# A change to a kernel

A Trainium2 kernel in raw Bass. Each change is traced through the code before it is run; then its result is given, and at the end why.

## The inputs

From the reference program:

~~~python
kernel_name = 'mk_adj_ffn_d2_adj_r2_8d6247'
~~~

The reference program's inputs, by name, type and shape:

~~~text
x: float32 [2048, 128]
adj: float32 [2048, 2048]
L0_gnn_w: float32 [128, 128]
L0_ffn_gate_w: float32 [128, 16]
L0_ffn_gate_b: float32 [16]
L0_ffn_w1: float32 [16, 128, 256]
L0_ffn_b1: float32 [16, 256]
L0_ffn_w2: float32 [16, 256, 128]
L0_ffn_b2: float32 [16, 128]
L0_ffn_gamma: float32 [128]
L0_ffn_beta: float32 [128]
L1_gnn_W_proj: float32 [128, 128]
L1_gnn_b_proj: float32 [128]
L1_gnn_W_gcn: float32 [128, 128]
L1_gnn_b_gcn: float32 [128]
L1_ffn_gate_w: float32 [128, 16]
L1_ffn_gate_b: float32 [16]
L1_ffn_w1: float32 [16, 128, 256]
L1_ffn_w2: float32 [16, 128, 256]
L1_ffn_w3: float32 [16, 256, 128]
~~~

## The kernel

This version passes the check below. Parts that the changes do not touch are left out, as marked.

~~~python
import concourse.bass as bass
from concourse import mybir
from contextlib import ExitStack
class Count:
    def __init__(self, engine, sem):
        self.engine, self.sem, self.n = engine, sem, 0
    def inc(self, instruction):
        instruction.then_inc(self.sem, 1)
        self.n += 1
    def wait(self):
        self.engine.wait_ge(self.sem, self.n)
def gnn_moe_gnn_moe_kernel(
    nc: bass.Bass,
    x: bass.AP,
    adj: bass.AP,
    L0_gnn_w: bass.AP,
    L0_ffn_gate_w: bass.AP,
    L0_ffn_gate_b: bass.AP,
    L0_ffn_w1: bass.AP,
    L0_ffn_b1: bass.AP,
    L0_ffn_w2: bass.AP,
    L0_ffn_b2: bass.AP,
# ... lines 23 to 34 left out
):
    f32, bf16 = mybir.dt.float32, mybir.dt.bfloat16
    i32, u32 = mybir.dt.int32, mybir.dt.uint32
    ALU = mybir.AluOpType
    ACT = mybir.ActivationFunctionType
    ENG = mybir.EngineType
    AX = mybir.AxisListType.X
    P = 128
    N, D = x.shape
    E, _, F = L0_ffn_w1.shape
    NT = N // P
    GT = 4
    NG = NT // GT
    GW = GT * P
    UNITS = [(0, 4), (4, 4), (8, 4), (12, 2), (14, 2)]
    NU = len(UNITS)
    MIXED = [(0, 2), (2, 2), (4, 4), (8, 4), (12, 4)]
    NM = len(MIXED)
    K = 2
    TOP = 350
    EPS = 1e-5
    C = K * GT
    RUN = N + P
    SLOTS = (K * N + E * (P - 1)) // P
    MAIN = K * N // P + E // 2 + 2
    RING = 4
    FH = F // P
    ROW = D + 2
    NOBODY = float(2 ** 20)
    LEAD = 8
    UP, DOWN = 2, 4
    FILTER_FROM, FILTER_TO = DOWN, MAIN
    WIDE_UNITS, CHUNKS = 3, 3 * NT
    EARLY = CHUNKS - (FILTER_TO - FILTER_FROM)
    ctx = ExitStack()
    with ctx:
        def sb(name, shape, dt=f32):
            return ctx.enter_context(nc.sbuf_tensor(name, shape, dt))
        def sem(name):
            return ctx.enter_context(nc.semaphore(name))
# ... lines 75 to 79 left out
        xres = sb("xres", [P, NT, D])
        xagg = sb("xagg", [P, NT, D])
# ... lines 82 to 88 left out
        ident = sb("ident", [P, P])
# ... lines 90 to 108 left out
        b1T = sb("b1T", [P, FH, E])
        deg = sb("deg", [P, NT])
        dis = sb("dis", [P, NT])
# ... lines 112 to 116 left out
        neg_half = sb("neg_half", [P, GT])
# ... lines 118 to 120 left out
        rstd = sb("rstd", [P, NT])
        shift = sb("shift", [P, NT])
# ... lines 123 to 155 left out
        b1_rows = slot_flat[0:E, 0:F]
# ... lines 157 to 160 left out
        EC = E * C
        def per_unit(u):
            n = UNITS[u][1]
            c = K * n
            ec = E * c
            flat = scratch[:, 128:192].bitcast(bf16)[:, 0:ec]
            return (n, c, ec, scratch[:, 0:n * E].rearrange("p (t e) -> p t e", t=n),
                    scratch[:, 64:64 + 8 * n].rearrange("p (t n) -> p t n", t=n),
                    scratch[:, 96:96 + 8 * n].bitcast(u32).rearrange("p (t n) -> p t n", t=n),
                    flat, flat.rearrange("p (e k t) -> p e k t", e=E, k=K))
# ... lines 171 to 177 left out
        bank = [ctx.enter_context(nc.psum_tensor(f"bank{n}", [P, 512], f32)) for n in range(8)]
        dispatched = nc.dram_tensor("dispatched", (E * RUN, ROW), f32, kind="Internal").ap()
        expert_out = nc.dram_tensor("expert_out", (K * N, D), f32, kind="Internal").ap()
        def pair(name):
            return [sem(f"{name}{l}") for l in range(2)]
        x_in = sem("x_in")
        small_in = sem("small_in")
# ... lines 185 to 191 left out
        b1_turned = sem("b1_turned")
        b1_ready = sem("b1_ready")
        adj_turned = sem("adj_turned")
        adjT_dve = sem("adjT_dve")
        adjT_act = sem("adjT_act")
        deg_ready = sem("deg_ready")
# ... lines 198 to 267 left out
        SMALL_LOADS = 13
        block = ctx.enter_context(nc.Block())
        def dve_blocks(t):
            return 2 - t % 2
        def dve_evicted(t):
            return sum(dve_blocks(r) for r in range(t))
        def routing_bank(u):
            return bank[(0, 1, 2, 1, 3)[u]]
        def sum_bank(u):
            return bank[(0, 1, 2, 3, 0)[u]][:, 0:UNITS[u][1] * P]
        def load_runs(engine, kind, l, experts):
            engine.wait_ge(consts, 1)
            engine.wait_ge(runs_known[l], 1)
            _, run_ends = nc.values_load_multi_w_load_instructions(
                run_end[0:1, experts[0]:experts[-1] + 1], engines=[kind], min_val=0, max_val=E * RUN - P,
                skip_runtime_bounds_check_because="an expert has at most N tokens of its run's N + P rows")
            for run_at in run_ends:
                engine.dma_start(dispatched[bass.ds(run_at, P), :], fill_rows[:]).then_inc(filled[l], 16)
        def piece(k):
            j, c = divmod(k, WIDE_UNITS)
            return adjT[:, j, c * GW:(c + 1) * GW]
        def late_piece(j):
            return adjT[:, j, WIDE_UNITS * GW:N]
        def window(table, kind, s, lo, hi, largest):
            _, values = nc.values_load_multi_w_load_instructions(
                table[0:1, bass.ds(s + (LEAD + lo), hi - lo)], engines=[kind], min_val=0, max_val=largest,
                skip_runtime_bounds_check_because="the vector engine clamps the tables' entries")
            return values
        def all_slots(table, kind, largest):
            half = MAIN // 2
            return window(table, kind, 0, 0, half, largest) + window(table, kind, half, 0, MAIN - half, largest)
        def run_slots(step, depth, held=None):
            for s in range(MAIN + depth):
                step(s, s, s, s // RING, s % RING, held)
        def live(lo, hi, back):
            return lo - back >= 0 and hi - back < MAIN
        def rounds(i, h, back):
            return i + (h - back) // RING, (h - back) % RING
        def is_beyond(engine):
            return engine.value_load(beyond[0:1, 0:1], min_val=0, max_val=1)
        def free_count(k, more):
            return k + 1 if len(more) == 1 else k + 1 + more[0]
        def beyond_main(engine, more, step):
            with engine.If(more[-1] > 0):
                with engine.Fori(MAIN, SLOTS) as s:
                    step(s, s - MAIN if len(more) == 1 else s - MAIN + more[0] * (SLOTS - MAIN))
        @block.sync
        def _(sp):
            more, exceeded = [], []
            for r in range(RING):
                sp.dma_start(nat[:, r, :], adj[r * P:(r + 1) * P, :]).then_inc(nat_in[r], 16)
                if r == 0:
                    sp.dma_start(xres[:], x.rearrange("(t p) d -> p t d", p=P)).then_inc(x_in, 16)
            with sp.Fori(1, NT // RING) as i:
                for r in range(RING):
                    sp.wait_ge(adj_turned, (i * RING + r - RING + 1) * GT)
                    sp.wait_ge(deg_ready, i * RING + r - RING + 1)
                    sp.wait_ge(nnz_ready, i * RING + r - RING + 1)
                    sp.dma_start(nat[:, r, :], adj[bass.ds((i * RING + r) * P, P), :]).then_inc(nat_in[r], 16)
# ... lines 327 to 335 left out
            ]:
                sp.dma_start(dst, src).then_inc(small_in, 16)
            sp.wait_ge(adj_turned, NT * GT)
            sp.wait_ge(deg_ready, NT)
            sp.wait_ge(nnz_ready, NT)
            sp.dma_start(w2_0, L0_ffn_w2.rearrange("e (h p) d -> p e h d", p=P)).then_inc(down_w_in[0], 16)
            def slots(l):
                load_runs(sp, ENG.SP, l, range(0, E // 2))
                def step(s, lo, hi, i, h, rows):
                    if live(lo, hi, 0):
                        if lo >= RING:
                            sp.wait_ge(row_turned[l], s - RING + 1)
                            sp.wait_ge(early_ready[l], s - RING + 1)
                        if isinstance(s, int) and s == 0:
                            sp.wait_ge(filled[l], 16 * E)
                            sp.wait_ge(scattered[l], 16 * K * NT)
                        sp.dma_start(slot_in[:, h, :],
                                     dispatched[bass.ds(rows[s], P), :]).then_inc(row_in[l][h], 16)
# ... lines 354 to 360 left out
                def one_more(s, k):
                    sp.wait_ge(x_free, free_count(k, more))
                    row, = window(slot_row, ENG.SP, s, 0, 1, E * RUN - P)
                    expert, = window(slot_expert, ENG.SP, s, 0, 1, E - 1)
                    sp.dma_start(slot_in[:, 0, :], dispatched[bass.ds(row, P), :]).then_inc(x_row_in, 16)
                    w = L0_ffn_w1.rearrange("e d f -> d e f") if l == 0 else w12_1.rearrange("p e w f -> p e (w f)")
                    sp.dma_start(up_w[l][:, 0:1, :], w[:, bass.ds(expert, 1), :]).then_inc(x_up_w_in, 16)
# ... lines 368 to 387 left out
            for g in range(NG):
                sp.wait_ge(combined[1], g + 1)
                sp.dma_start(out[g * GW:(g + 1) * GW, :].rearrange("(t p) d -> p t d", p=P),
                             xres[:, g * GT:(g + 1) * GT, :]).then_inc(stored, 16)
            sp.wait_ge(stored, 16 * NG)
        @block.gpsimd
        def _(pool):
            more = []
            G = nc.gpsimd
# ... lines 397 to 409 left out
            ]:
                steps.inc(ins)
            steps.wait()
            for ins in [
                G.affine_select(out=ident[:], in_=ident[:], compare_op=ALU.is_equal, fill=0.0,
# ... lines 415 to 425 left out
            ]:
                steps.inc(ins)
            steps.wait()
            G.memset(flag[:], 0).then_inc(consts, 1)
            def send_tokens(l):
                for u, (t0, n) in enumerate(UNITS):
                    pool.wait_ge(routed[l], u + 1)
                    for t in range(t0, t0 + n):
                        for k in range(K):
                            G.indirect_dma_start(
                                out=dispatched, out_offset=bass.IndirectOffsetOnAxis(ap=pos[:, k, t:t + 1], axis=0),
                                in_=xmoe[:, t, :], in_offset=None).then_inc(scattered[l], 16)
            last_row = pool.to_reg(K * N - 1)
            def return_rows(l):
                pool.wait_ge(slots_known[l], 1)
                def step(s, lo, hi, i, h, _):
                    if live(lo, hi, 0):
                        pool.wait_ge(early_ready[l], s + 1)
                        pool.wait_ge(out_ready[l], s + 1)
                        G.indirect_dma_start(
                            out=expert_out, out_offset=bass.IndirectOffsetOnAxis(ap=early[:, s:s + 1], axis=0),
                            in_=slot_out[:, h, :], in_offset=None, bounds_check=last_row,
                            oob_is_err=False).then_inc(row_out[l][h], 16)
                def carry(cell, signal):
                    G.tensor_tensor(carrier[:, cell:cell + 1], fill_rows[:, 0:1], fill_rows[:, 0:1],
                                    ALU.add).then_inc(signal, 1)
                def one_more(s, k):
                    pool.wait_ge(x_free, free_count(k, more))
                    pool.wait_ge(x_early, k + 1)
                    G.tensor_tensor(dest[:, 0:1], early[:, bass.ds(s, 1)], fill_rows[:, 0:1].bitcast(i32),
                                    ALU.add).then_inc(x_dest, 1)
                    pool.wait_ge(x_dest, k + 1)
                    pool.wait_ge(x_out_ready, k + 1)
                    carry(0, x_may_send)
                    G.indirect_dma_start(
                        out=expert_out, out_offset=bass.IndirectOffsetOnAxis(ap=dest[:, 0:1], axis=0),
                        in_=slot_out[:, 0, :], in_offset=None, bounds_check=last_row,
                        oob_is_err=False).then_inc(x_row_out, 16)
                    pool.wait_ge(x_may_send, k + 1)
                    pool.wait_ge(x_row_out, 16 * (k + 1))
                    carry(1, x_free)
                more.append(is_beyond(pool))
                run_slots(step, 0)
                with pool.If(more[-1] > 0):
                    for h in range(RING):
                        pool.wait_ge(row_out[l][h], 16 * len(range(h, MAIN, RING)))
                    carry(1, x_free)
                beyond_main(pool, more, one_more)
                with pool.If(more[-1] > 0):
                    done = SLOTS - MAIN
                    pool.wait_ge(x_free, free_count(done if l == 0 else more[0] * done + done, more))
                    carry(0, x_finished[l])
            def scale_and_shift(t0, n, signal):
                r, v = rstd[:, t0:t0 + n], shift[:, t0:t0 + n]
                steps.inc(G.tensor_scalar(v, mv[:, t0:t0 + n, 1], EPS, None, ALU.add))
                steps.wait()
                steps.inc(G.tensor_tensor(r, v, neg_half[:, 0:n], ALU.pow))
                steps.wait()
                steps.inc(G.tensor_tensor(v, mv[:, t0:t0 + n, 0], r, ALU.mult))
                steps.wait()
                G.tensor_scalar(v, v, -1.0, None, ALU.mult).then_inc(signal, 1)
            for g in range(NG):
                r, d, m = (a[:, g * GT:(g + 1) * GT] for a in (rstd, dis, shift))
                pool.wait_ge(input_stats_ready, g + 1)
                steps.inc(G.tensor_scalar(m, mv[:, g * GT:(g + 1) * GT, 1], EPS, None, ALU.add))
                steps.wait()
                steps.inc(G.tensor_tensor(r, m, neg_half[:], ALU.pow))
                pool.wait_ge(deg_ready, (g + 1) * GT)
                steps.inc(G.tensor_scalar(d, deg[:, g * GT:(g + 1) * GT], 1.0, None, ALU.add))
                steps.wait()
                steps.inc(G.tensor_tensor(d, d, neg_half[:], ALU.pow))
                steps.wait()
                steps.inc(G.tensor_tensor(r, r, d, ALU.mult))
                steps.wait()
                steps.inc(G.tensor_tensor(m, mv[:, g * GT:(g + 1) * GT, 0], r, ALU.mult))
                steps.wait()
                G.tensor_scalar(m, m, -1.0, None, ALU.mult).then_inc(xs_scale, 1)
                pool.wait_ge(xs_scale, g + 1)
                for t in range(g * GT, (g + 1) * GT):
                    last = G.tensor_scalar(xagg[:, t, :], xres[:, t, :], rstd[:, t:t + 1], shift[:, t:t + 1],
                                           ALU.mult, ALU.add)
                last.then_inc(xs_ready, 1)
            def unit_scales(l):
                for u in (0, 1):
                    pool.wait_ge(unit_stats, 2 * l + u + 1)
                    scale_and_shift(UNITS[u][0], UNITS[u][1], stats_ready[l])
            unit_scales(0)
            send_tokens(0)
            return_rows(0)
            pool.wait_ge(xn_ready[0], 3)
            pool.wait_ge(xn_small, 2)
            for t0, n in MIXED:
                xg = xres[:, t0:t0 + n, :]
                steps.inc(G.tensor_tensor(xg, xg, beta[:, :].unsqueeze(1).to_broadcast([P, n, D]), ALU.add))
            steps.wait()
            for m, (t0, n) in enumerate(MIXED):
                pool.wait_ge(mix_stats, m + 1)
                r, v = rstd[:, t0:t0 + n], shift[:, t0:t0 + n]
                steps.inc(G.tensor_scalar(v, mv[:, t0:t0 + n, 1], EPS, None, ALU.add))
                steps.wait()
                G.tensor_tensor(r, v, neg_half[:, 0:n], ALU.pow).then_inc(mix_scale, 1)
                pool.wait_ge(mix_scale, m + 1)
                pool.wait_ge(xn1_stats, m + 1)
                scale_and_shift(t0, n, xn1_scale)
            unit_scales(1)
            send_tokens(1)
            return_rows(1)
        @block.scalar
        def _(act):
            more = []
            for t in range(NT):
                act.wait_ge(nat_in[t % RING], (t // RING + 1) * 16)
                nc.scalar.activation(junkA, nat[:, t % RING, :], ACT.Copy,
                                     accum_out=deg[:, t:t + 1]).then_inc(deg_ready, 1)
                for q in range(dve_blocks(t), GT):
                    act.wait_ge(adj_turned, t * GT + q + 1)
                    nc.scalar.copy(adjT[:, q * GT:(q + 1) * GT, t * P:(t + 1) * P],
                                   bank[4 + q][:, :].rearrange("p (a b) -> p a b", a=GT)).then_inc(adjT_act, 1)
                act.wait_ge(deg_ready, t + 1)
            def aggregated_out(l, u):
                source, copy = sum_bank(u), wide[:, u % 2, 0:UNITS[u][1] * P]
                act.wait_ge(agg_done[l], u + 1)
                if u >= 2:
                    act.wait_ge(z_done[l], u - 1)
                if l == 0:
                    nc.scalar.copy(copy, source).then_inc(agg_out[l], 1)
                else:
                    nc.scalar.activation(copy, source, ACT.Relu, bias=gcn_b[:, 0:1]).then_inc(agg_out[l], 1)
            def elu_halves(u):
                t0, n = UNITS[u]
                act.wait_ge(z_done[0], u + 1)
                if u >= 1:
                    act.wait_ge(elu_used, 2 * u)
                z = bank[4 + u % 2]
                for t in range(n):
                    scale = dis[:, t0 + t:t0 + t + 1]
                    nc.scalar.activation(tmpA[:, t * P:(t + 1) * P], z[:, t * P:(t + 1) * P], ACT.Relu, scale=scale)
                    last = nc.scalar.activation(tmpB[:, t * P:(t + 1) * P], z[:, t * P:(t + 1) * P], ACT.Exp,
                                                scale=scale)
                last.then_inc(elu_parts, 1)
            def tokens_out(l, u):
                t0, n = UNITS[u]
                act.wait_ge(stats_ready[l], u + 1)
                for t in range(t0, t0 + n):
                    last = nc.scalar.activation(xmoe[:, t, 0:D], xres[:, t, :], ACT.Identity,
                                                bias=shift[:, t:t + 1], scale=rstd[:, t:t + 1])
                last.then_inc(xn_ready[l], 1)
            def xnT_out(l, u):
                n = UNITS[u][1]
                act.wait_ge(xn_turned[l], u + 1)
                if u >= 2:
                    act.wait_ge(logits_done[l], u - 1)
                nc.scalar.copy(xnT[u % 2][:, 0:n * P], bank[6 + u % 2][:, 0:n * P]).then_inc(xnT_ready[l], 1)
            def gap_exponent(l):
                act.wait_ge(gap_ready[l], NU)
                nc.scalar.activation(gap[:], gap[:], ACT.Exp).then_inc(gap_exp[l], 1)
                load_runs(act, ENG.Activation, l, range(E // 2, E))
            def filter_piece(k, a):
                act.wait_ge(squared, k + 1)
                nc.scalar.activation(a, a, ACT.Tanh).then_inc(filtered, 1)
# ... lines 586 to 604 left out
            def gatesT_out(g):
                act.wait_ge(gates_turned, g + 1)
                if g >= 2:
                    act.wait_ge(bias_done, g - 1)
                nc.scalar.copy(gatesT[g % 2], bank[4 + g % 2][0:E, :]).then_inc(gatesT_ready, 1)
            def up_weights(l, i, h, expert):
                w = L0_ffn_w1.rearrange("e d f -> d e f") if l == 0 else w12_1.rearrange("p e w f -> p e (w f)")
                act.dma_start(up_w[l][:, h:h + 1, :], w[:, bass.ds(expert, 1), :]).then_inc(up_w_in[l][h], 16)
            def first_up_weights(l):
                half = MAIN // 2
                held = window(slot_expert, ENG.Activation, 0, 0, half, E - 1)
                for s in range(UP):
                    up_weights(l, 0, s, held[s])
                return held + window(slot_expert, ENG.Activation, half, 0, MAIN - half, E - 1)
            def row_to_send(s, lo, i, h):
                ri, rh = rounds(i, h, DOWN)
                act.wait_ge(down_done[1], s - DOWN + 1)
                if lo - DOWN >= RING:
                    act.wait_ge(row_out[1][rh], 16 * ri)
                nc.scalar.copy(slot_out[:, rh, :], bank[6 + (h - DOWN) % 2][:, 0:D]).then_inc(out_ready[1], 1)
# ... lines 625 to 639 left out
            fl = act.value_load(flag[0:1, 0:1], min_val=0, max_val=N)
            act.wait_ge(b1_ready, 1)
            more.append(is_beyond(act))
            held = first_up_weights(0)
            run_slots(step0, DOWN, held)
            def one_more0(s, k):
                expert, = window(slot_expert, ENG.Activation, s, 0, 1, E - 1)
                act.wait_ge(x_up_done, k + 1)
                for f in range(FH):
                    last = nc.scalar.activation(hidT[:, 0, f * P:(f + 1) * P], bank[2][:, f * P:(f + 1) * P],
                                                ACT.Relu, bias=b1T[:, f, bass.ds(expert, 1)])
                last.then_inc(x_hidT_ready, 1)
# ... lines 652 to 664 left out
            def next_tokens(m):
                t0, n = MIXED[m]
                act.wait_ge(xn1_scale, m + 1)
                for t in range(t0, t0 + n):
                    last = nc.scalar.activation(xagg[:, t, :], xres[:, t, :], ACT.Identity,
                                                bias=shift[:, t:t + 1], scale=rstd[:, t:t + 1])
                last.then_inc(xn1_ready, 1)
            def next_turned(m):
                n = MIXED[m][1]
                act.wait_ge(xn1_turned, m + 1)
                nc.scalar.copy(wide[:, 0, 0:n * P], bank[4][:, 0:n * P]).then_inc(xn1T_ready, 1)
            def next_hidden(m):
                n = MIXED[m][1]
                act.wait_ge(proj_done, m + 1)
                nc.scalar.activation(wide[:, 1, 0:n * P], bank[5][:, 0:n * P], ACT.Tanh,
                                     bias=proj_b[:, 0:1]).then_inc(h2_ready, 1)
            def next_features(m):
                t0, n = MIXED[m]
                act.wait_ge(feat_done, m + 1)
                nc.scalar.copy(xagg[:, t0:t0 + n, :],
                               bank[6][:, 0:n * P].rearrange("p (a b) -> p a b", a=n)).then_inc(feat_ready, 1)
            def late_filter(first, end):
                for j in range(first, end):
                    filter_piece(CHUNKS + j, late_piece(j))
# ... lines 689 to 722 left out
            def step1(s, lo, hi, i, h, experts):
                if live(lo, hi, DOWN):
                    row_to_send(s, lo, i, h)
                if live(lo, hi, UP):
                    b = (h - UP) % 2
                    act.wait_ge(up_done[1], s - UP + 1)
                    if lo - UP >= 2:
                        act.wait_ge(hidT_ready[1], s - UP - 1)
                    nc.scalar.activation(silu[:, b, :], bank[2 + b][:, 0:F], ACT.Silu).then_inc(silu_ready, 1)
                if live(lo, hi, -UP):
                    up_weights(1, *rounds(i, h, -UP), experts[s + UP])
# ... lines 734 to 738 left out
            def one_more1(s, k):
                act.wait_ge(x_up_done, k + 1)
                nc.scalar.activation(silu[:, 0, :], bank[2][:, 0:F], ACT.Silu).then_inc(x_silu, 1)
                act.wait_ge(x_down_done, k + 1)
                nc.scalar.copy(slot_out[:, 0, :], bank[6][:, 0:D]).then_inc(x_out_ready, 1)
            beyond_main(act, more, one_more1)
        @block.vector
        def _(dve):
            more = []
            V = nc.vector
            steps = Count(dve, dve_step)
            def run(ins):
                steps.inc(ins)
                steps.wait()
            def rsqrt(y, v, add, n=GT):
                root_v, root_t = root_v4[:, 0:n], root_t4[:, 0:n]
                run(V.tensor_scalar(root_v, v, add, None, ALU.add))
                run(V.tensor_scalar(y.bitcast(i32), root_v.bitcast(i32), -0.5, float(0x5F3759DF),
                                    ALU.mult, ALU.add))
                for _ in range(3):
                    run(V.tensor_tensor(root_t, y, y, ALU.mult))
                    run(V.scalar_tensor_tensor(out=root_t, in0=root_t, scalar=-0.5, in1=root_v,
                                               op0=ALU.mult, op1=ALU.mult))
                    run(V.scalar_tensor_tensor(out=y, in0=root_t, scalar=1.5, in1=y,
                                               op0=ALU.add, op1=ALU.mult))
            signalled = {}
            def layer_stats(src, t0, signal=None, n=GT):
                for t in range(n):
                    steps.inc(V.bn_stats(stats[:, t, :], src[:, t0 + t, :]))
                steps.wait()
                for t in range(n):
                    last = V.bn_aggr(mv[:, t0 + t, :], stats[:, t, :])
                    if signal is None or t < n - 1:
                        steps.inc(last)
                    else:
                        last.then_inc(signal, 1)
                steps.wait()
                if signal is not None:
                    signalled[signal] = signalled.get(signal, 0) + 1
                    dve.wait_ge(signal, signalled[signal])
            for g in range(NG):
                for r in range(RING):
                    t = g * RING + r
                    dve.wait_ge(nat_in[r], (g + 1) * 16)
                    V.tensor_scalar(junkV, nat[:, r, :], 0.0, 0.0, ALU.is_gt, ALU.add,
                                    accum_out=nnz[:, t:t + 1]).then_inc(nnz_ready, 1)
                    for q in range(dve_blocks(t)):
                        dve.wait_ge(adj_turned, t * GT + q + 1)
                        V.tensor_copy(adjT[:, q * GT:(q + 1) * GT, t * P:(t + 1) * P],
                                      bank[4 + q][:, :].rearrange("p (a b) -> p a b", a=GT)).then_inc(adjT_dve, 1)
                    dve.wait_ge(nnz_ready, t + 1)
                    if t == 0:
                        dve.wait_ge(x_in, 16)
                        layer_stats(xres, 0, input_stats_ready)
                if g < NG - 1:
                    layer_stats(xres, (g + 1) * GT, input_stats_ready)
            run(V.tensor_scalar(over[:], nnz[:], float(TOP), None, ALU.is_gt))
            steps.inc(V.tensor_reduce(over_any[:], over[:], AX, ALU.max))
            dve.wait_ge(b1_turned, 1)
            V.tensor_copy(b1T[:, :, :], bank[4][:, 0:FH * E].rearrange("p (f e) -> p f e", f=FH)).then_inc(b1_ready, 1)
            def residual(l, u):
                t0, n = UNITS[u]
                xg = xres[:, t0:t0 + n, :]
                z = bank[4 + u % 2][:, 0:n * P].rearrange("p (t d) -> p t d", t=n)
                if l == 1:
                    dve.wait_ge(z_done[l], u + 1)
                    V.tensor_tensor(xg, z, xg, ALU.add).then_inc(z_used, 1)
                    dve.wait_ge(z_used, u + 1)
                    return
                relu, exp = tmpA[:, 0:n * P], tmpB[:, 0:n * P]
                dve.wait_ge(elu_parts, u + 1)
                V.scalar_tensor_tensor(out=relu, in0=exp, scalar=1.0, in1=relu, op0=ALU.min,
                                       op1=ALU.add).then_inc(elu_used, 1)
                dve.wait_ge(elu_used, 2 * u + 1)
                V.scalar_tensor_tensor(out=xg, in0=relu.rearrange("p (t d) -> p t d", t=n), scalar=-1.0, in1=xg,
                                       op0=ALU.add, op1=ALU.add).then_inc(elu_used, 1)
                dve.wait_ge(elu_used, 2 * u + 2)
            def statistics(l, u):
                t0, n = UNITS[u]
                if u < 2:
                    layer_stats(xres, t0, unit_stats, n)
                    return
                layer_stats(xres, t0, None, n)
                rsqrt(rstd[:, t0:t0 + n], mv[:, t0:t0 + n, 1], EPS, n)
                dve.wait_ge(stats_ready[l], u)
                V.scalar_tensor_tensor(out=shift[:, t0:t0 + n], in0=mv[:, t0:t0 + n, 0], scalar=-1.0,
                                       in1=rstd[:, t0:t0 + n], op0=ALU.mult,
                                       op1=ALU.mult).then_inc(stats_ready[l], 1)
            def small_tokens(l, u):
                t0, n = UNITS[u]
                dve.wait_ge(stats_ready[l], u + 1)
                for t in range(t0, t0 + n):
                    last = V.tensor_scalar(xmoe[:, t, 0:D], xres[:, t, :], rstd[:, t:t + 1], shift[:, t:t + 1],
                                           ALU.mult, ALU.add)
                last.then_inc(xn_small, 1)
            def gate_unit(l, u):
# ... lines 835 to 839 left out
                for t in range(n):
                    steps.inc(V.max(out=top[:, t, :], in_=logits[:, t, :]))
                steps.wait()
                for t in range(n):
                    steps.inc(V.max_index(out=topi[:, t, :], in_max=top[:, t, :], in_values=logits[:, t, :]))
                steps.wait()
                steps.inc(V.tensor_copy(chosen[:, :, t0:t0 + n], topi[:, :, 0:K].rearrange("p t k -> p k t")))
                steps.wait()
                for k in range(K):
                    V.tensor_tensor(onehot[:, :, k, :], iota_e[:, :].unsqueeze(2).to_broadcast([P, E, n]),
# ... lines 850 to 876 left out
            def plan_slots(l):
# ... lines 878 to 897 left out
                steps.inc(V.tensor_scalar(se_f[:], bank[5][:, 0:SLOTS], float(E - 1), None, ALU.min))
                steps.wait()
                V.tensor_scalar(slot_expert[0:1, LEAD:LEAD + SLOTS], bank[5][0:1, 0:SLOTS], float(E - 1), None,
                                ALU.min).then_inc(slots_known[l], 1)
            def token_weights(l):
                dve.wait_ge(gap_exp[l], 1)
                run(V.tensor_scalar(wsum[:], gap[:], 1.0, None, ALU.add))
                run(V.reciprocal(wk[:, 0, :], wsum[:]))
                run(V.tensor_tensor(wk[:, 1, :], wk[:, 0, :], gap[:], ALU.mult))
                steps.inc(V.tensor_tensor(swap[:, 0, :], chosen[:, 0, :], chosen[:, 1, :], ALU.is_gt))
                steps.inc(V.tensor_tensor(swap[:, 1, :], chosen[:, 0, :], chosen[:, 1, :], ALU.is_le))
                steps.wait()
                for k in range(K):
                    run(V.tensor_tensor(wsum[:], swap[:, 1 - k, :], wk[:, 0, :], ALU.mult))
                    run(V.tensor_tensor(wrow[:, k, :], swap[:, k, :], wk[:, 1, :], ALU.mult))
                    run(V.tensor_tensor(wrow[:, k, :], wrow[:, k, :], wsum[:], ALU.add))
            def square_piece(a):
                V.scalar_tensor_tensor(out=a, in0=a, scalar=0.0, in1=a, op0=ALU.max,
                                       op1=ALU.mult).then_inc(squared, 1)
            def combine(l, g, t0, n, acc):
                dve.wait_ge(tok_in[l][g], 16)
                for k in range(K):
# ... lines 920 to 927 left out
                    if k == 0:
                        steps.wait()
                steps.wait()
                dve.wait_ge(combined[l], g + 1)
            run(V.tensor_copy(base[:], base0[:]))
# ... lines 933 to 968 left out
            def bias_in(g):
                dve.wait_ge(bias_done, g + 1)
                steps.inc(V.tensor_tensor(xagg[:, g * GT:(g + 1) * GT, :],
                                          bank[g][:, :].rearrange("p (t d) -> p t d", t=GT),
                                          xmoe[:, g * GT:(g + 1) * GT, 0:D], ALU.add))
            def row_to_send(s, lo, i, h):
                ri, rh = rounds(i, h, DOWN)
                dve.wait_ge(down_done[0], s - DOWN + 1)
                if lo - DOWN >= RING:
                    dve.wait_ge(row_out[0][rh], 16 * ri)
                V.tensor_copy(slot_out[:, rh, :], bank[6 + (h - DOWN) % 2][:, 0:D]).then_inc(out_ready[0], 1)
            def row_arrived(l, s, lo, i, h):
                dve.wait_ge(row_turned[l], s + 1)
                V.tensor_copy(slotT[:, h % 2, :], bank[h % 2][:, 0:P]).then_inc(rowT_ready[l], 1)
                dve.wait_ge(row_in[l][h], 16 * (i + 1))
                V.scalar_tensor_tensor(out=early[:, bass.ds(s, 1)], in0=slot_in[:, h, D + 1:D + 2],
                                       scalar=se_f[:, bass.ds(s, 1)], in1=slot_in[:, h, D:D + 1],
                                       op0=ALU.is_equal, op1=ALU.add).then_inc(early_ready[l], 1)
            def step0(s, lo, hi, i, h, _):
                if live(lo, hi, DOWN):
                    row_to_send(s, lo, i, h)
                if live(lo, hi, 0):
                    row_arrived(0, s, lo, i, h)
                if lo >= FILTER_FROM and hi < FILTER_TO:
                    square_piece(piece(EARLY + s - FILTER_FROM))
            def row_beyond(l, s, k):
                dve.wait_ge(x_row_turned, k + 1)
                V.tensor_copy(slotT[:, 0, :], bank[0][:, 0:P]).then_inc(x_rowT_ready, 1)
                dve.wait_ge(x_row_in, 16 * (k + 1))
                V.scalar_tensor_tensor(out=early[:, bass.ds(s, 1)], in0=slot_in[:, 0, D + 1:D + 2],
                                       scalar=se_f[:, bass.ds(s, 1)], in1=slot_in[:, 0, D:D + 1],
                                       op0=ALU.is_equal, op1=ALU.add).then_inc(x_early, 1)
            def one_more0(s, k):
                row_beyond(0, s, k)
                dve.wait_ge(x_down_done, k + 1)
                V.tensor_copy(slot_out[:, 0, :], bank[6][:, 0:D]).then_inc(x_out_ready, 1)
# ... lines 1005 to 1016 left out
                    def chained(ins):
                        ins.then_inc(exact_step, 1)
                        k[0] += 1
                        dve.wait_ge(exact_step, r * per + k[0])
                        V.memset(over[:, 1:2], 0.0)
# ... lines 1022 to 1048 left out
            for g in range(NG - 1):
                bias_in(g)
            steps.wait()
            for m, (t0, n) in enumerate(MIXED):
                if m == 1:
# ... lines 1054 to 1056 left out
                for t in range(t0, t0 + n):
                    steps.inc(V.scalar_tensor_tensor(out=xagg[:, t, :], in0=xagg[:, t, :], scalar=mv[:, t, 0:1],
                                                     in1=gamma[:], op0=ALU.subtract, op1=ALU.mult))
                steps.wait()
                dve.wait_ge(mix_scale, m + 1)
                for t in range(t0, t0 + n):
                    steps.inc(V.scalar_tensor_tensor(out=xres[:, t, :], in0=xagg[:, t, :], scalar=rstd[:, t:t + 1],
                                                     in1=xres[:, t, :], op0=ALU.mult, op1=ALU.add))
                steps.wait()
                layer_stats(xres, t0, xn1_stats, n)
            dve.wait_ge(xn1_scale, NM)
# ... lines 1068 to 1096 left out
            def step1(s, lo, hi, i, h, _):
                if live(lo, hi, UP):
                    b = (h - UP) % 2
                    dve.wait_ge(silu_ready, s - UP + 1)
                    if lo - UP >= 2:
                        dve.wait_ge(down_done[1], s - UP - 1)
                    V.tensor_tensor(hidT[:, b, :], silu[:, b, :], bank[2 + b][:, F:2 * F],
                                    ALU.mult).then_inc(hidT_ready[1], 1)
                if live(lo, hi, 0):
                    row_arrived(1, s, lo, i, h)
            def one_more1(s, k):
                row_beyond(1, s, k)
                dve.wait_ge(x_silu, s - (MAIN - 1))
                V.tensor_tensor(hidT[:, 0, :], silu[:, 0, :], bank[2][:, F:2 * F],
                                ALU.mult).then_inc(x_hidT_ready, 1)
# ... lines 1112 to 1118 left out
        def _(pe):
            more = []
            T = nc.tensor
            pe.wait_ge(consts, 1)
            def products(g, tiles, first, last):
                return [lambda j=j: T.matmul(bank[g][:], xagg[:, j, :], adjT[:, j, g * GW:(g + 1) * GW],
                                             start=(j == first), stop=(j == last)) for j in tiles]
            def adj_rows(g, beside):
                for r in range(RING):
                    t = g * RING + r
                    pe.wait_ge(nat_in[r], (g + 1) * 16)
                    for q in range(GT):
                        if t >= 1:
                            mine = dve_blocks(t - 1)
                            if q < mine:
                                pe.wait_ge(adjT_dve, dve_evicted(t - 1) + q + 1)
                            else:
                                pe.wait_ge(adjT_act, GT * (t - 1) - dve_evicted(t - 1) + q - mine + 1)
                        for b in range(GT):
                            last = T.transpose(bank[4 + q][:, b * P:(b + 1) * P],
                                               nat[:, r, (q * GT + b) * P:(q * GT + b + 1) * P], ident[:])
                        last.then_inc(adj_turned, 1)
                        at = r * GT + q
                        if at == GT and beside:
                            all_in(g - 1)
                        if at >= GT:
                            steps = GT * (RING - 1)
                            for go in beside[(at - GT) * len(beside) // steps:(at - GT + 1) * len(beside) // steps]:
                                go()
            def all_in(g):
                rows = (g + 1) * RING
                pe.wait_ge(adjT_dve, dve_evicted(rows))
                pe.wait_ge(adjT_act, GT * rows - dve_evicted(rows))
                pe.wait_ge(xs_ready, g + 1)
            beside = []
            for g in range(NG):
                adj_rows(g, beside)
                beside = [go for i in range(min(g + 1, 2))
                          for go in products(i, range(0 if i == g else g * GT, (g + 1) * GT), 0, NT)]
            all_in(NG - 1)
            def to_token_major(l, u):
                n = UNITS[u][1]
                pe.wait_ge(agg_out[l], u + 1)
                if u >= 2 and l == 0:
                    pe.wait_ge(elu_parts, u - 1)
                if u >= 2 and l == 1:
                    pe.wait_ge(z_used, u - 1)
                for b in range(n):
                    o, a = bank[4 + u % 2][:, b * P:(b + 1) * P], wide[:, u % 2, b * P:(b + 1) * P]
                    last = T.matmul(o, a, gnn_w[:], start=True, stop=True) if l == 0 else T.transpose(o, a, ident[:])
                last.then_inc(z_done[l], 1)
            def turn_tokens(l, u):
                t0, n = UNITS[u]
                if u < 3:
                    pe.wait_ge(xn_ready[l], u + 1)
                else:
                    pe.wait_ge(xn_small, 2 * l + u - 2)
                if u >= 2:
                    pe.wait_ge(xnT_ready[l], u - 1)
                for b in range(n):
                    last = T.transpose(bank[6 + u % 2][:, b * P:(b + 1) * P], xmoe[:, t0 + b, 0:D], ident[:])
                last.then_inc(xn_turned[l], 1)
            def gate_logits(l, u):
                pe.wait_ge(xnT_ready[l], u + 1)
                for b in range(UNITS[u][1]):
                    last = T.matmul(routing_bank(u)[:, b * E:(b + 1) * E], xnT[u % 2][:, b * P:(b + 1) * P],
                                    gate_w[l][:], start=True, stop=True)
                last.then_inc(logits_done[l], 1)
            def count_ranks(l, u):
                ec, m = per_unit(u)[2], per_unit(u)[6]
                b = routing_bank(u)
                pe.wait_ge(onehot_ready[l], K * (u + 1))
                if l == 0 and u == 2:
                    T.matmul(b[:, 400:401], ones[:], over_any[:], start=True, stop=True)
                T.matmul(b[:, 128:128 + ec], not_before[:], m, start=True, stop=True)
                T.matmul(b[:, 256:256 + ec], ones[:], m, start=True, stop=True).then_inc(ranks_done[l], 1)
            def replicate_plan(l):
                pe.wait_ge(plan_ready, l + 1)
                T.matmul(bank[5][:, 0:2 * SLOTS], ones[:], by_slot, start=True,
                         stop=True).then_inc(plan_turned, 1)
            def unit_product(l, u, j, last):
                t0, n = UNITS[u]
                if u == NU - 1 and j == 0:
                    pe.wait_ge(routed[l], 1)
                if last and l == 0:
                    for t in range(n):
                        T.matmul(sum_bank(u)[:, t * P:(t + 1) * P], xagg[:, t0 + t, :], ident[:],
                                 start=False, stop=False)
                product = T.matmul(sum_bank(u), xagg[:, j, :], adjT[:, j, t0 * P:(t0 + n) * P],
                                   start=(j == 0), stop=last)
                if last:
                    product.then_inc(agg_done[l], 1)
            held_flag = []
            def slots(l):
                w_down = w2_0 if l == 0 else w3_1
                up = F if l == 0 else 2 * F
                def step(s, lo, hi, i, h, experts):
                    if live(lo, hi, DOWN):
                        b = (h - DOWN) % 2
                        pe.wait_ge(hidT_ready[l], s - DOWN + 1)
                        if lo - DOWN >= 2:
                            pe.wait_ge(out_ready[l], s - DOWN - 1)
                        for f in range(FH):
                            last = T.matmul(bank[6 + b][:, 0:D], hidT[:, b, f * P:(f + 1) * P],
                                            w_down[:, bass.ds(experts[s - DOWN], 1), f, :],
                                            start=(f == 0), stop=(f == FH - 1))
                        last.then_inc(down_done[l], 1)
                    if live(lo, hi, UP):
# ... lines 1227 to 1236 left out
                    if live(lo, hi, 0):
                        pe.wait_ge(row_in[l][h], 16 * (i + 1))
                        if lo >= 2:
                            pe.wait_ge(rowT_ready[l], s - 1)
                        T.transpose(bank[h % 2][:, 0:P], slot_in[:, h, 0:D], ident[:]).then_inc(row_turned[l], 1)
                pe.wait_ge(slots_known[l], 1)
                pe.wait_ge(down_w_in[l], 16)
# ... lines 1244 to 1247 left out
                def one_more(s, k):
                    expert, = window(slot_expert, ENG.PE, s, 0, 1, E - 1)
                    pe.wait_ge(x_row_in, 16 * (k + 1))
                    T.transpose(bank[0][:, 0:P], slot_in[:, 0, 0:D], ident[:]).then_inc(x_row_turned, 1)
                    pe.wait_ge(x_rowT_ready, k + 1)
                    pe.wait_ge(x_up_w_in, 16 * (k + 1))
                    for f in range(up // P):
                        last = T.matmul(bank[2][:, f * P:(f + 1) * P], up_w[l][:, 0, f * P:(f + 1) * P],
                                        slotT[:, 0, :], start=True, stop=True)
                    last.then_inc(x_up_done, 1)
                    pe.wait_ge(x_hidT_ready, k + 1)
                    for f in range(FH):
                        last = T.matmul(bank[6][:, 0:D], hidT[:, 0, f * P:(f + 1) * P],
                                        w_down[:, bass.ds(expert, 1), f, :], start=(f == 0), stop=(f == FH - 1))
                    last.then_inc(x_down_done, 1)
                beyond_main(pe, more, one_more)
            pe.wait_ge(small_in, 16 * SMALL_LOADS)
            for f in range(FH):
                last = T.transpose(bank[4][:, f * E:(f + 1) * E], b1_rows[:, f * P:(f + 1) * P], ident[0:E, 0:E])
            last.then_inc(b1_turned, 1)
            pe.wait_ge(b1_ready, 1)
            done = 0
            todo = [(u, j, j == NT - 1) for u in range(NU) for j in range(0 if u >= 2 else NT - GT, NT)]
            def until(n):
                nonlocal done
                for u, j, last in todo[done:n]:
                    unit_product(0, u, j, last)
                done = max(done, n)
            until(5)
            to_token_major(0, 0)
            until(9)
            to_token_major(0, 1)
            until(14)
            turn_tokens(0, 0)
            until(15)
            gate_logits(0, 0)
            until(18)
            count_ranks(0, 0)
            turn_tokens(0, 1)
            until(19)
            gate_logits(0, 1)
            until(22)
            count_ranks(0, 1)
            until(28)
            to_token_major(0, 2)
# ... lines 1293 to 1345 left out
            def until1(n):
                nonlocal done, opened
                for u, j, last in todo[done:n]:
                    if opened < NM and j >= MIXED[opened][0]:
                        opened += 1
                        if opened == 1:
                            pe.wait_ge(filtered, CHUNKS)
                        pe.wait_ge(feat_ready, opened)
                    if u == WIDE_UNITS:
                        pe.wait_ge(filtered, CHUNKS + j + 1)
                    unit_product(1, u, j, last)
                done = max(done, n)
            def next_turn(m):
                t0, n = MIXED[m]
                pe.wait_ge(xn1_ready, m + 1)
                for b in range(n):
                    last = T.transpose(bank[4][:, b * P:(b + 1) * P], xagg[:, t0 + b, :], ident[:])
                last.then_inc(xn1_turned, 1)
            def next_proj(m):
                n = MIXED[m][1]
                pe.wait_ge(xn1T_ready, m + 1)
                T.matmul(bank[5][:, 0:n * P], proj_w[:], wide[:, 0, 0:n * P], start=True,
                         stop=True).then_inc(proj_done, 1)
            def next_feat(m):
                pe.wait_ge(h2_ready, m + 1)
                for b in range(MIXED[m][1]):
                    last = T.matmul(bank[6][:, b * P:(b + 1) * P], wide[:, 1, b * P:(b + 1) * P], gcn_w[:],
                                    start=True, stop=True)
                last.then_inc(feat_done, 1)
# ... lines 1375 to 1436 left out
_INS = ['x', 'adj', 'L0_gnn_w', 'L0_ffn_gate_w', 'L0_ffn_gate_b', 'L0_ffn_w1', 'L0_ffn_b1', 'L0_ffn_w2', 'L0_ffn_b2',
        'L0_ffn_gamma', 'L0_ffn_beta', 'L1_gnn_W_proj', 'L1_gnn_b_proj', 'L1_gnn_W_gcn', 'L1_gnn_b_gcn',
        'L1_ffn_gate_w', 'L1_ffn_gate_b', 'L1_ffn_w1', 'L1_ffn_w2', 'L1_ffn_w3']
_OUTS = [((2048, 128), 'float32')]
def kernel(**inputs):
# ... lines 1442 to 1447 left out
    for name in _INS:
        a = _np.ascontiguousarray(inputs[name])
        arrays[f"in_{name}_dram"] = a
        args.append(nc.dram_tensor(f"in_{name}_dram", a.shape, _mybir.dt.from_np(a.dtype), kind="ExternalInput").ap())
    for i, (shape, dtype) in enumerate(_OUTS):
        dt = _mybir.dt.from_np(_np.dtype(dtype))
        args.append(nc.dram_tensor(f"out_{i}_dram", shape, dt, kind="ExternalOutput").ap())
# ... lines 1455 to 1458 left out
~~~

## The check

Each version is built for the chip and then run in the instruction-level simulator with its race detector on. The run must end, and the outputs must be finite and agree with the reference within bounds. A version can fail by a data race, a semaphore race, a deadlock, NaN or inf, wrong values, a read of memory that it has not written, or a refusal by the build. The simulator fills memory that was never written with NaN and refuses most reads of bytes that still belong to an earlier tile. The race detector takes semaphore waits and drains, with what follows from them, as order. Queue order serves between TensorE's matmuls and transposes, except in the row-tile case below; on another engine it does not order a compute instruction's write after an earlier compute instruction's read, whatever the distance. It also counts as data races, when nothing orders them, two engines on one PSUM bank and 32-partition quadrant, reads included; two matmuls from different row tiles of one tiling mode into one bank and quadrant; and two Pool instructions in which different Q7 cores both read or both write the same 16 partitions, the cores being counted from each operand's start partition. A wait on an engine's compute instruction covers its earlier compute instructions. Most reads of SBUF or PSUM bytes last written under another tensor's name are refused, padding included.

## Change 1, to the kernel above

~~~diff
--- before.py
+++ after.py
@@ -485,25 +485,30 @@
                 steps.wait()
                 G.tensor_scalar(v, v, -1.0, None, ALU.mult).then_inc(signal, 1)
             for g in range(NG):
-                r, d, m = (a[:, g * GT:(g + 1) * GT] for a in (rstd, dis, shift))
+                r, m = (a[:, g * GT:(g + 1) * GT] for a in (rstd, shift))
                 pool.wait_ge(input_stats_ready, g + 1)
                 steps.inc(G.tensor_scalar(m, mv[:, g * GT:(g + 1) * GT, 1], EPS, None, ALU.add))
                 steps.wait()
                 steps.inc(G.tensor_tensor(r, m, neg_half[:], ALU.pow))
-                pool.wait_ge(deg_ready, (g + 1) * GT)
-                steps.inc(G.tensor_scalar(d, deg[:, g * GT:(g + 1) * GT], 1.0, None, ALU.add))
-                steps.wait()
-                steps.inc(G.tensor_tensor(d, d, neg_half[:], ALU.pow))
-                steps.wait()
-                steps.inc(G.tensor_tensor(r, r, d, ALU.mult))
                 steps.wait()
                 steps.inc(G.tensor_tensor(m, mv[:, g * GT:(g + 1) * GT, 0], r, ALU.mult))
                 steps.wait()
                 G.tensor_scalar(m, m, -1.0, None, ALU.mult).then_inc(xs_scale, 1)
                 pool.wait_ge(xs_scale, g + 1)
                 for t in range(g * GT, (g + 1) * GT):
-                    last = G.tensor_scalar(xagg[:, t, :], xres[:, t, :], rstd[:, t:t + 1], shift[:, t:t + 1],
-                                           ALU.mult, ALU.add)
+                    steps.inc(G.tensor_scalar(xagg[:, t, :], xres[:, t, :], rstd[:, t:t + 1], shift[:, t:t + 1],
+                                              ALU.mult, ALU.add))
+                for lo, n in ((0, GT),) if g < NG - 1 else ((0, GT - 1), (GT - 1, 1)):
+                    t0 = g * GT + lo
+                    pool.wait_ge(deg_ready, t0 + n)
+                    steps.inc(G.tensor_scalar(dis[:, t0:t0 + n], deg[:, t0:t0 + n], 1.0, None, ALU.add))
+                    steps.wait()
+                    steps.inc(G.tensor_tensor(dis[:, t0:t0 + n], dis[:, t0:t0 + n], neg_half[:, 0:n], ALU.pow))
+                    steps.wait()
+                    for t in range(t0, t0 + n):
+                        last = G.tensor_scalar(xagg[:, t, :], xagg[:, t, :], dis[:, t:t + 1], None, ALU.mult)
+                        if t < (g + 1) * GT - 1:
+                            steps.inc(last)
                 last.then_inc(xs_ready, 1)
             def unit_scales(l):
                 for u in (0, 1):
@@ -533,10 +538,16 @@
         @block.scalar
         def _(act):
             more = []
-            for t in range(NT):
+            def degrees(t):
                 act.wait_ge(nat_in[t % RING], (t // RING + 1) * 16)
                 nc.scalar.activation(junkA, nat[:, t % RING, :], ACT.Copy,
                                      accum_out=deg[:, t:t + 1]).then_inc(deg_ready, 1)
+            for t in range(NT):
+                if t < NT - 1:
+                    degrees(t)
+                if t == NT - 2:
+                    act.wait_ge(deg_ready, t + 1)
+                    degrees(t + 1)
                 for q in range(dve_blocks(t), GT):
                     act.wait_ge(adj_turned, t * GT + q + 1)
                     nc.scalar.copy(adjT[:, q * GT:(q + 1) * GT, t * P:(t + 1) * P],
@@ -795,7 +806,7 @@
             run(V.tensor_scalar(over[:], nnz[:], float(TOP), None, ALU.is_gt))
             steps.inc(V.tensor_reduce(over_any[:], over[:], AX, ALU.max))
             dve.wait_ge(b1_turned, 1)
-            V.tensor_copy(b1T[:, :, :], bank[4][:, 0:FH * E].rearrange("p (f e) -> p f e", f=FH)).then_inc(b1_ready, 1)
+            V.tensor_copy(b1T[:, :, :], bank[3][:, 0:FH * E].rearrange("p (f e) -> p f e", f=FH)).then_inc(b1_ready, 1)
             def residual(l, u):
                 t0, n = UNITS[u]
                 xg = xres[:, t0:t0 + n, :]
@@ -1150,11 +1161,22 @@
                 pe.wait_ge(adjT_dve, dve_evicted(rows))
                 pe.wait_ge(adjT_act, GT * rows - dve_evicted(rows))
                 pe.wait_ge(xs_ready, g + 1)
+            def own_tokens(u):
+                t0, n = UNITS[u]
+                for t in range(n):
+                    T.matmul(sum_bank(u)[:, t * P:(t + 1) * P], xagg[:, t0 + t, :], ident[:],
+                             start=False, stop=False)
             beside = []
             for g in range(NG):
                 adj_rows(g, beside)
                 beside = [go for i in range(min(g + 1, 2))
                           for go in products(i, range(0 if i == g else g * GT, (g + 1) * GT), 0, NT)]
+            own_tokens(0)
+            pe.wait_ge(small_in, 16 * SMALL_LOADS)
+            for f in range(FH):
+                last = T.transpose(bank[3][:, f * E:(f + 1) * E], b1_rows[:, f * P:(f + 1) * P], ident[0:E, 0:E])
+            last.then_inc(b1_turned, 1)
+            own_tokens(1)
             all_in(NG - 1)
             def to_token_major(l, u):
                 n = UNITS[u][1]
@@ -1200,10 +1222,8 @@
                 t0, n = UNITS[u]
                 if u == NU - 1 and j == 0:
                     pe.wait_ge(routed[l], 1)
-                if last and l == 0:
-                    for t in range(n):
-                        T.matmul(sum_bank(u)[:, t * P:(t + 1) * P], xagg[:, t0 + t, :], ident[:],
-                                 start=False, stop=False)
+                if last and l == 0 and u >= 2:
+                    own_tokens(u)
                 product = T.matmul(sum_bank(u), xagg[:, j, :], adjT[:, j, t0 * P:(t0 + n) * P],
                                    start=(j == 0), stop=last)
                 if last:
@@ -1261,11 +1281,6 @@
                                         w_down[:, bass.ds(expert, 1), f, :], start=(f == 0), stop=(f == FH - 1))
                     last.then_inc(x_down_done, 1)
                 beyond_main(pe, more, one_more)
-            pe.wait_ge(small_in, 16 * SMALL_LOADS)
-            for f in range(FH):
-                last = T.transpose(bank[4][:, f * E:(f + 1) * E], b1_rows[:, f * P:(f + 1) * P], ident[0:E, 0:E])
-            last.then_inc(b1_turned, 1)
-            pe.wait_ge(b1_ready, 1)
             done = 0
             todo = [(u, j, j == NT - 1) for u in range(NU) for j in range(0 if u >= 2 else NT - GT, NT)]
             def until(n):
@@ -1274,6 +1289,7 @@
                     unit_product(0, u, j, last)
                 done = max(done, n)
             until(5)
+            pe.wait_ge(b1_ready, 1)
             to_token_major(0, 0)
             until(9)
             to_token_major(0, 1)
~~~

### Trace

1. Hunks in order.
 - Pool input loop: the product with `d` leaves `rstd`. `xagg` is now written twice: scaled by rstd/shift, then multiplied in place by `dis`. For g = 3, `deg_ready` is waited in two pieces. Touches `dis`, `deg`, `xagg`, `steps`, `xs_ready`.
 - ACT loop: a `degrees(t)` helper; row 15's degree moves ahead of row 14's copies. Touches `junkA`, `deg`, `nat`, `deg_ready`.
 - DVE: `b1T` is read from bank 3, not bank 4.
 - PE: new `own_tokens`; units 0 and 1 issue it before `all_in(NG - 1)`, and the b1 transposes go between them, into bank 3.
 - `unit_product`: own tokens only for u >= 2.
 - PE: the old b1 block goes with its `small_in` and `b1_ready` waits; `b1_ready` is waited after `until(5)`.

2. Pool, g = 0. `r` takes the pow, and the retained `steps.wait()` follows before `m = mean * r` reads it. `m` is negated with `xs_scale`, and `pool.wait_ge(xs_scale, g + 1)` orders the four first writes of `xagg[:, t, :]`. Each does `steps.inc`. Then comes the piece (0, 4): `deg_ready` 4, the add into `dis[:, 0:4]`, `steps.wait()`. Does that wait cover the `xagg` writes before the in-place multiply? The count holds their four increments plus the add, so yes. The pow of `dis` is waited as well before `dis[:, t:t + 1]` is read as a scalar. The Trainium skill's GPSIMD page warns that consecutive Pool instructions do not hold the cores against one another; each dependent pair here has a semaphore wait, and all operands start at partition 0.

3. Pool, g = 3. Pieces (0, 3) and (3, 1). The first has t0 = 12 and waits `deg_ready` 15, covering columns 12 to 14; t = 12, 13, 14 are all below 15, so all are counted in `steps`. The second has t0 = 15 and waits 16. Only t = 15 escapes `steps.inc`, and it receives `last.then_inc(xs_ready, 1)`. For g = 0 the condition excludes t = 3 only, so each instruction gets exactly one increment. `neg_half[:, 0:n]` has width 3 or 1, matching `dis`. The ACT write of `deg[:, 15]` may run beside the read of `deg[:, 12:15]`, but the bytes are disjoint. The result is (x - mean) * rstd * dis, as before.

4. Other readers of the changed values. `rstd` no longer holds the `dis` factor. The printed next use of `rstd[:, 0:4]` is `scale_and_shift`, which overwrites it; the earlier scalar reads were counted in `steps` and waited. `dis` is read by ACT in `elu_halves` after `z_done[0]`, which follows PE's wait for `xs_ready` 4, later than every write of `dis`. PE reads `xagg` only behind `xs_ready`, raised after the second write; a wait on that instruction covers the earlier ones.

5. ACT. For t = 0: `degrees(0)`, copies, `act.wait_ge(deg_ready, 1)`. For t = 14: `degrees(14)`, wait for 15, `degrees(15)`, copies of row 14, wait for 15. For t = 15: no degrees, copies, wait for 16. Are two writes of `junkA` ever unordered? Between 14 and 15 the added wait orders them, and elsewhere the trailing wait does. Columns are filled once each, and increments stay in order, so Pool's 15 means rows 0 to 14.

6. Could the advance stall? ACT now needs `nat_in[3]` at 64 before it evicts row 14. SP issues that load after `adj_turned` 48, `deg_ready` 12 and `nnz_ready` 12, which are rows 0 to 11. PE reaches 48 with evictions through row 10, done in earlier ACT trips. There is no cycle. The reload of the nat region for `w2_0` still waits for `deg_ready` NT.

7. `own_tokens(0)` adds `xagg[:, 0..3]` into bank 0 with `start=False`. Has bank 0 been opened? `products(0, ...)` with j = 0 and `start=True` goes out beside `adj_rows(1)` over all 512 columns. Unit 1's list, made after g = 1, starts with j = 0 and runs beside `adj_rows(2)`. The slices over at = 4..15 use up the whole list, so both banks are open with their bits set; the PSUM page of the Trainium skill says a matmul without `first_mm` then accumulates. No later `start=True` hits them before the final product: u = 0 and u = 1 resume at j = 12.

8. Are the token tiles ready? `adj_rows(3, beside)` calls `all_in(2)` at at == 4, waiting for `xs_ready` 3, that is tiles 0 to 11. `own_tokens` of units 0 and 1 use tiles 0 to 7. Pool may still be writing tiles 12 to 15, which are disjoint. Each unit adds its own tokens once: the new calls for 0 and 1, and `u >= 2` for the rest.

9. Bank 3 for b1. During the adjacency phase transposes use banks 4 to 7 and products use banks 0 and 1, so bank 3 has no other accessor. DVE waits for `b1_turned`, copies, and raises `b1_ready`. Next PE use of bank 3 is unit 3: in `todo`, units 0 and 1 hold indices 0 to 7, unit 2 holds 8 to 23, unit 3 starts at 24. PE waits for `b1_ready` after index 4, so the DVE read precedes that write. Unit 3's `start=True` clears the bits the transposes set. The copy reads the same columns 0:FH * E that the transposes write.

10. The moved `small_in` wait. The transposes read `b1_rows`, filled by the SP loads, behind `small_in` 16 * 13. Can it hang now? SP starts these loads after row 15's load, whose PE conditions end at `adj_turned` 48; PE has signalled all 64 before waiting. Lines 327 to 335 are partly left out, but PE raised no other signal between the old and the new place except through `all_in`, which only waits. Evictions and Pool run on without PE. The tensor and its loading are untouched.

11. The removed `b1_ready` also stood before bank 4's reuse. Does `to_token_major(0, 0)` still follow the evictions from bank 4? `all_in(3)` waits for every `adjT_dve` and `adjT_act` increment, so it does. `until(5)` touches only banks 0 and 1, which DVE does not read then; `agg_done` for unit 0 lets ACT read bank 0 while PE writes bank 1. `b1T` itself is still guarded for ACT by `b1_ready`.

12. Weighing: no fault is found. The riskiest access is the b1 transposes in bank 3 against unit 3's sums and the DVE copy, closed by `pe.wait_ge(b1_ready, 1)` after `until(5)`. Next is the in-place `xagg` multiply, closed by the `steps.wait()` after the `dis` pow. The forecast is that the version passes.

Verdict before the run: it passes the check (chance of passing: 90 in 100).

### Result

The version passed the check. It also gave the right result on a Trainium2 chip.

## Why change 1 passed

A near version failed with a data race:

~~~text
PsumBankConflict: PSUM bank conflict (core 0): PE WRITE(bank4) and the earlier DVE READ(bank4) both use PSUM bank 4, partitions 0-31, and nothing orders them: the earlier instruction is DVE instruction #72 and engine PE is only synchronized with DVE instructions through #70.
Prior Instruction I-4340 : DVE TensorCopy wait:S[adj_turned]>=61 out=[dt.float32@adjT_set+1920:[[32768, 128], [2048, 4], [1, 128]]] in=[dt.float32@bank4_set:[[512, 128], [1, 512]]]  update:S[adjT_dve]++1
[cut]
~~~

From that version to this one:

~~~diff
--- before.py
+++ after.py
@@ -807,5 +807,5 @@
             steps.inc(V.tensor_reduce(over_any[:], over[:], AX, ALU.max))
             dve.wait_ge(b1_turned, 1)
-            V.tensor_copy(b1T[:, :, :], bank[4][:, 0:FH * E].rearrange("p (f e) -> p f e", f=FH)).then_inc(b1_ready, 1)
+            V.tensor_copy(b1T[:, :, :], bank[3][:, 0:FH * E].rearrange("p (f e) -> p f e", f=FH)).then_inc(b1_ready, 1)
             def residual(l, u):
                 t0, n = UNITS[u]
@@ -1175,5 +1175,5 @@
             pe.wait_ge(small_in, 16 * SMALL_LOADS)
             for f in range(FH):
-                last = T.transpose(bank[4][:, f * E:(f + 1) * E], b1_rows[:, f * P:(f + 1) * P], ident[0:E, 0:E])
+                last = T.transpose(bank[3][:, f * E:(f + 1) * E], b1_rows[:, f * P:(f + 1) * P], ident[0:E, 0:E])
             last.then_inc(b1_turned, 1)
             own_tokens(1)
~~~

The b1 transposes now run before `all_in(NG - 1)`, the wait that covers the last evictions of banks 4 to 7. In the old place, after it, bank 4 was safe.

In the near version they wrote bank 4 there. The message pairs that PE write with DVE TensorCopy I-4340, `wait:S[adj_turned]>=61`, reading bank 4. 61 is 15 * 4 + 0 + 1, so this is row 15's first eviction. PE waits for a row's evictions only at the next row's transposes or in `all_in`; row 15 has no next row, so nothing ordered the pair. PE was synchronised with DVE only through #70, the copy being #72.

The differing lines move the transposes and `b1T`'s copy to `bank[3]`. No eviction reads it: adjacency uses `bank[4 + q]`, early products banks 0 and 1. Its next printed PE use is unit 3's sums, after `until(5)` and `pe.wait_ge(b1_ready, 1)`, which orders them behind the DVE read.

The deciding rule is the check's: two engines on one PSUM bank and 32-partition quadrant must be ordered, reads included. The PSUM page of the Trainium skill states the same as a hardware error, raised when the two accesses meet in time, so the near version could fail on a chip (not run there). This version also gave the right result on a chip.

The trace in hindsight. The forecast was right. Steps 9 and 11 decided it: no other accessor of bank 3 in the adjacency phase, `b1_ready` before unit 3, and bank 4's last evictions covered by `all_in`. Recounted: `todo` has 4 + 4 + 16 entries before unit 3, so it starts at 24, as said; `until(5)` ends at index 4.

Step 10 rests partly on the left-out small loads, and says so; the pass settles that the moved `small_in` wait does not hang, and that the doubled `xagg` writes and the split `deg_ready` waits are ordered.

To carry over. When PE work is moved ahead of a wait that collects evictions, check for each PSUM bank it writes whether another engine's last reads are still outstanding, and which later wait guards that bank's next writer.
